# A change to a kernel

A Trainium2 kernel in raw Bass. Each change is traced through the code before it is run; then its result is given, and at the end why.

## The inputs

From the reference program:

~~~python
kernel_name = 'mk_prb_d1_jaxref_r8_eb7d6d'
~~~

The reference program's inputs, by name, type and shape:

~~~text
L0_attn_x: float32 [4, 1024, 128]
L0_attn_norm_g: float32 [128]
L0_attn_norm_b: float32 [128]
L0_attn_qw: float32 [128, 128]
L0_attn_kw: float32 [128, 128]
L0_attn_vw: float32 [128, 128]
L0_attn_ow: float32 [128, 128]
L0_attn_ob: float32 [128]
L0_attn_ffn_norm_g: float32 [128]
L0_attn_ffn_norm_b: float32 [128]
L0_attn_w1: float32 [256, 128]
L0_attn_b1: float32 [256]
L0_attn_w2: float32 [128, 256]
L0_attn_b2: float32 [128]
L0_ffn_wqkv: float32 [2, 128, 1536]
L0_ffn_q_scale: float32 [2, 64]
L0_ffn_k_scale: float32 [2, 64]
L0_ffn_wo: float32 [2, 512, 128]
L0_ffn_ln_g: float32 [2, 128]
L0_ffn_ln_b: float32 [2, 128]
L0_ffn_w1: float32 [2, 128, 682]
L0_ffn_b1: float32 [2, 682]
L0_ffn_w2: float32 [2, 341, 128]
L0_ffn_b2: float32 [2, 128]
~~~

## The kernel

This version passes the check below. Parts that the changes do not touch are left out, as marked.

~~~python
from contextlib import ExitStack
import concourse.bass as bass
import numpy as np
from concourse import mybir
F32 = mybir.dt.float32
BF16 = mybir.dt.bfloat16
ALU = mybir.AluOpType
ACT = mybir.ActivationFunctionType
AX = mybir.AxisListType
P = 128
NB = 4
T = 1024
NT = T // P
D = 128
RH, RD = 16, 8
BL = 32
NBL = P // BL
NG = 4
DEPTH = 2
H, DH = 8, 64
INNER = H * DH
WIN = 64
# ... lines 23 to 27 left out
C_ID, C_GRP, C_GQ, C_GK, C_BD, C_VM, C_CAUSAL = 0, 128, 256, 384, 512, 640, 768
C_HM = C_CAUSAL + BL
C_GM, C_SD = C_HM + NG, C_HM + 2 * NG
C_END = C_SD + 1
MASK_END = 3 * P + WIN
def constants():
# ... lines 34 to 66 left out
    before = (i[:WIN, None] <= i[None, :WIN])
# ... lines 68 to 74 left out
def need(eng, sem, value):
    if isinstance(value, int) and value <= 0:
        return
    eng.wait_ge(sem, value)
def program(nc, a, out):
    with ExitStack() as ctx:
        def sb(name, shape, dt=F32):
            return ctx.enter_context(nc.sbuf_tensor(name, shape, dt))
        def sem(name):
            return ctx.enter_context(nc.semaphore(name))
        cst = sb("cst", [P, C_END])
        ident = cst[:, C_ID:C_ID + P]
        group_avg = cst[:, C_GRP:C_GRP + P]
        causal = cst[:, C_CAUSAL:C_CAUSAL + BL]
        decay_q = cst[:, C_GQ:C_GQ + P]
        decay_k = cst[:, C_GK:C_GK + P]
        same_head = cst[:, C_BD:C_BD + P].rearrange("p (c n) -> p c n", c=NBL)
        value_mask = cst[:, C_VM:C_VM + BL].rearrange("p (h d) -> p h d", h=NG)
        place_mask = cst[:, C_HM:C_HM + NG]
        group_mask = cst[:, C_GM:C_GM + NG]
# ... lines 95 to 114 left out
        aT = sb("aT", [P, 8, P])
# ... lines 116 to 136 left out
        m1 = sb("m1", [P, 2, 2 * INNER])
# ... lines 138 to 146 left out
        prT = sb("prT", [P, H, P])
# ... lines 148 to 151 left out
        lmv = sb("lmv", [P, NB, 2])
        lbst = sb("lbst", [P, NB, 6])
        lvar = sb("lvar", [P, NB])
        lrs = sb("lrs", [P, NB])
        hn = sb("hn", [P, NB, D])
        hs = hn
# ... lines 158 to 160 left out
        xa = sb("xa", [P, NB, P])
        asq = sb("asq", [P, P])
        ass = sb("ass", [P, 2, 2])
        ars = sb("ars", [P, 2, 2])
        aqk = sb("aqk", [P, 2, 2, P])
        avm = sb("avm", [P, 2, NBL, P])
        aqkT = sb("aqkT", [P, 2, 2, P])
        araw = pr[:, :, :, :].rearrange("p u h n -> p (u h) n")[:, 0:8, :]
# ... lines 169 to 176 stand in the diff
        value_weights = aT[:, 2, :].rearrange("p (g h d) -> p g h d", g=NG, h=NG)
# ... lines 178 to 194 stand in the diff
        memset_done, mask_done = sem("memset_done"), sem("mask_done")
        xn_act, shift_done = sem("xn_act"), sem("shift_done")
        xst_done, st_done, var_done, rstd_done, xn_done, xnt_mm, xnt_ev, cs_done = (
# ... lines 198 to 200 left out
        gn = [{n: sem(f"gn{k}_{n}") for n in ("agg", "dve", "mm", "var", "rs", "done")} for k in range(2)]
        LS = {n: sem(n) for n in (
            "qk_mm", "v_mm", "sq_done", "ss_done", "mul_done", "max_ss", "rn_done", "add_done",
            "qkn_done", "t_mm", "t_ev", "v_ev", "s_mm", "mx_done", "sub_done", "exp_done",
            "pt_mm", "pt_ev", "o_mm", "rec_done", "o_done", "ot_mm", "ot_ev", "wo_mm", "xr_carried", "xr_done", "hs",
            "ln_mm", "ln_bst", "ln_st", "ln_eps", "ln_rs", "hn_done", "hnt_mm", "hnt_ev", "ag_mm", "gelu_done",
            "hf_done", "w2_mm", "x2_done")}
        h_ld = [sem(f"h_ld{b}") for b in range(NB)]
        v_top = [sem(f"v_top{b}") for b in range(NB)]
# ... lines 210 to 216 stand in the diff
        out_steps = out.rearrange("b (t p) d -> t p b d", p=P)
        block = ctx.enter_context(nc.Block())
        def need_apart(eng, sem, value):
            if isinstance(value, int):
                return need(eng, sem, value)
            register = eng.to_reg(value)
            eng.wait_ge(cst_ld, 32)
            eng.wait_ge(sem, register)
        def counted(eng, value):
            return value if isinstance(value, int) else eng.to_reg(value)
        def step_count(step):
            return NT * step[0] + step[1]
        def count(step, b):
            return NB * step_count(step) + b
# ... lines 231 to 236 left out
        def is_start(step):
            return step[0] == 0 and is_first(step)
# ... lines 239 to 256 left out
        def sp_shift(sp, step, b):
            src = xnT if step[0] == 0 else x2T
            for rows, back in ((slice(0, 64), 0), (slice(64, P), 1)):
                col0 = step[1] * P + 1 - back
# ... lines 261 to 314 left out
        def pool_slot(eng, new, old, ff, k):
# ... lines 316 to 322 left out
            if k == 0 and ff and ff[0] == 1:
                need_apart(eng, S["hs"], 2 * step_count(ff) + 2)
                if old:
# ... lines 326 to 334 stand in the diff
            block = block_tile(ff) if k == 2 else None
            if block is not None:
                for j in range(2):
                    eng.wait_ge(G["decayed"], 2 * block + j + 1)
                    eng.tensor_scalar(gg[:, j, :], gg[:, j, :], 1.0, 1.0, ALU.add, ALU.mult).then_inc(G["floor"], 1)
            if new:
                n = count(new, k)
# ... lines 342 to 344 left out
            if block is not None:
                for j in range(2):
                    eng.wait_ge(G["inverse"], 2 * block + j + 1)
                    eng.tensor_tensor(afh[:, j, :], afh[:, j, :], gg[:, j, :], ALU.mult).then_inc(G["silu"], 1)
        def pool_norm(eng, n, k):
            S = LS
            need_apart(eng, S["ss_done"], n + 1)
            eng.tensor_scalar(rn[:, k % 2, :], ss[:, k % 2, :], 1e-24, None, ALU.max).then_inc(S["max_ss"], 1)
            eng.wait_ge(S["max_ss"], n + 1)
            eng.tensor_tensor(rn[:, k % 2, :], rn[:, k % 2, :], half_neg[:, 0:2 * H], ALU.pow).then_inc(S["rn_done"], 1)
        def pool_ln(eng, step):
            S, ct = LS, step_count(step)
            need_apart(eng, S["ln_st"], NB * ct + NB)
            eng.tensor_scalar(lvar[:, :], lmv[:, :, 1], EPS, None, ALU.add).then_inc(S["ln_eps"], 1)
            eng.wait_ge(S["ln_eps"], ct + 1)
            eng.tensor_tensor(lrs[:, :], lvar[:, :], half_neg[:, 0:NB], ALU.pow).then_inc(S["ln_rs"], 1)
        def pool_add(eng, n, k):
            S = LS
            eng.wait_ge(S["mul_done"], 2 * n + 2)
            eng.tensor_tensor(m1[:, k % 2, :], m1[:, k % 2, :], m2[:, :], ALU.add).then_inc(S["add_done"], 1)
        def pool_scale(eng, n, k):
            S = LS
            eng.wait_ge(S["add_done"], n + 1)
            eng.wait_ge(S["rn_done"], n + 1)
            need(eng, S["t_mm"], 2 * (n - 1))
            eng.tensor_tensor(qkn[:, k % 2, :].rearrange("p (h d) -> p h d", d=DH),
                              m1[:, k % 2, :].rearrange("p (h d) -> p h d", d=DH),
                              rn[:, k % 2, :].unsqueeze(2).broadcast_to([P, 2 * H, DH]),
                              ALU.mult).then_inc(S["qkn_done"], 1)
        def pool_retention_norm(eng, t, b):
            n = 4 * t + b
            need_apart(eng, A["sqq"], 2 * n + 2)
            eng.tensor_scalar(ars[:, b % 2, :], ass[:, b % 2, :], 1e-24, None, ALU.max).then_inc(A["floor"], 1)
            eng.wait_ge(A["floor"], n + 1)
            eng.tensor_tensor(ars[:, b % 2, :], ars[:, b % 2, :], half_neg[:, 0:2], ALU.pow).then_inc(A["rs"], 1)
# ... lines 380 to 392 stand in the diff
            pool_state(eng, t)
        def pool_state(eng, t):
            eng.wait_ge(A["y_mm"], 4 * t + 4)
            eng.tensor_tensor(state[:, :, :], state[:, :, :], state_decay.unsqueeze(2).broadcast_to([P, NB, BL]),
# ... lines 397 to 403 stand in the diff
            need(eng, A["st_mm"], n - 1)
# ... lines 405 to 414 stand in the diff
            eng.tensor_tensor(grs[:, :], gtmp[:, 0, :], half_neg[:, 0:NB], ALU.pow).then_inc(g["rs"], 1)
        @block.gpsimd
        def _(eng):
            eng.memset(half_neg[:, :], -0.5).then_inc(memset_done, 1)
            eng.memset(state[:, :, :], 0.0).then_inc(memset_done, 1)
            eng.memset(avm[:, :, :, :], 0.0).then_inc(memset_done, 1)
            eng.memset(vx[:, :, :, :], 0.0).then_inc(memset_done, 1)
# ... lines 422 to 440 left out
            def rotary_table(l, g):
                eng.tensor_tensor(rope[l][:, :, g, :], tab[:, :, g, :],
                                  gain[l][:, g, :].unsqueeze(1).broadcast_to([P, NT, DH]),
                                  ALU.mult).then_inc(rope_done, 1)
                for s in range(2):
                    eng.tensor_tensor(rope[l][:, :, 2 + g, 32 * s:32 * s + 32], tab[:, :, 2 + g, 32 * s:32 * s + 32],
                                      gain[l][:, g, 32 - 32 * s:64 - 32 * s].unsqueeze(1).broadcast_to([P, NT, 32]),
                                      ALU.mult).then_inc(rope_done, 1)
# ... lines 449 to 463 left out
            place = (ACT.Gelu, ACT.Exp).index(function)
            eng.activation(warm[:, place:place + 1], half_neg[:, 0:1], function)
        def act_slot(eng, new, old, ff, k):
# ... lines 467 to 476 stand in the diff
                eng.wait_ge(S["t_mm"], 2 * m + 1)
                if not is_start(step):
                    eng.wait_ge(k_kept[b], 16 * step_count(step))
                eng.activation(kT[b][:, :, 0:P], pT[:, 512:1024].rearrange("p (c n) -> p c n", c=4), ACT.Copy).then_inc(S["t_ev"], 1)
                eng.wait_ge(S["t_mm"], 2 * m + 2)
                eng.activation(qT[:, :, :], pT[:, 0:512].rearrange("p (c n) -> p c n", c=4), ACT.Copy).then_inc(S["t_ev"], 1)
            if new:
                eng.wait_ge(S["v_mm"], n + 1)
                if not is_start(new):
                    eng.wait_ge(v_kept[k], 16 * step_count(new))
                eng.activation(vown[k][:, :, 0:DH], pV[:, :].rearrange("p (h d) -> p h d", h=H), ACT.Copy).then_inc(S["v_ev"], 1)
            weighted = at(new, old, k - 3)
            if weighted:
                eng.wait_ge(S["pt_mm"], weighted[2] + 1)
                eng.activation(prT[:, :, :], pT[:, :].rearrange("p (h n) -> p h n", h=H), ACT.Copy).then_inc(S["pt_ev"], 1)
            if k > 0:
                act_output(eng, old, k)
# ... lines 494 to 501 stand in the diff
                act_load_table(eng, ACT.Gelu)
                if ff[0] == 1:
                    eng.wait_ge(G["silu"], 2 * ff[1] + 2)
                act_gelu(eng, ff, 0)
            if new:
                eng.wait_ge(S["qk_mm"], n + 1)
                need(eng, S["ss_done"], n)
                eng.activation(sq[:, :], pQK[:, :], ACT.Square).then_inc(S["sq_done"], 1)
            if k == 0:
# ... lines 511 to 514 left out
                    act_gelu(eng, ff, 2)
                if ff and old:
# ... lines 517 to 533 stand in the diff
        def act_shift_residual(eng, step):
            S = LS
            eng.wait_ge(S["xr_done"], count(step, NB - 1) + 1)
            need(eng, S["hnt_mm"], step_count(step))
            eng.activation(hs[0:64, :, :], xr[0:64, :, 1:1 + P], ACT.Copy).then_inc(S["hs"], 1)
            eng.activation(hs[64:P, :, :], xr[64:P, :, 0:P], ACT.Copy).then_inc(S["hs"], 1)
        def act_exp(eng, b, n):
            eng.wait_ge(LS["sub_done"], n + 1)
            eng.activation(pr[:, b % 2, :, :], pr[:, b % 2, :, :], ACT.Exp).then_inc(LS["exp_done"], 1)
        def act_output(eng, step, b):
            if step:
                eng.wait_ge(LS["ot_mm"], count(step, b) + 1)
                bank = pV if b == 0 else pM
                eng.activation(oT[:, :, :], bank[:, :].rearrange("p (c n) -> p c n", c=4), ACT.Copy).then_inc(LS["ot_ev"], 1)
        def act_gelu(eng, step, k):
            S, l, ct, m = LS, step[0], step_count(step), CHUNKS[k][1]
            eng.wait_ge(S["ag_mm"], NC * ct + k + 1)
            if k >= 2:
# ... lines 552 to 596 stand in the diff
            for b in range(NB):
                eng.activation(xa[:, b, :], x1T[:, b, bass.ds(t * P, P)], ACT.Identity, bias=gsh[1][:, b:b + 1],
                               scale=gsc[1][:, b:b + 1]).then_inc(G["xa"], 1)
        def act_block_decay(eng, step, t):
            eng.wait_ge(LS["hf_done"], NC * step_count(step) + NC)
# ... lines 602 to 605 left out
        def _(eng):
# ... lines 607 to 621 left out
            for g, n in enumerate(("q_scale", "k_scale")):
                for l in range(DEPTH):
                    eng.dma_start(gain[l][:, g, :], a["L0_ffn_" + n][l:l + 1, :].broadcast_to([P, DH])).then_inc(gain_ld, 16)
# ... lines 625 to 630 left out
            for g in range(2):
                eng.wait_ge(awt_mm, g + 1)
                eng.activation(aT[:, 4 * g:4 * g + 4, :], pT[:, 512 * g:512 * g + 512].rearrange("p (k n) -> p k n", k=4),
                               ACT.Copy).then_inc(awt_ev, 1)
# ... lines 635 to 659 left out
        def dve_rotate(eng, step, k, weighted, ff=None, normed=None):
            S, (l, t), n = LS, step, count(step, k)
            qk = pQK[:, :].rearrange("p (g h d) -> p g h d", g=2, h=H)
# ... lines 663 to 665 left out
            def turn(m, src, by, shape, **sizes):
                eng.tensor_tensor(m.rearrange(shape, g=2, h=H, **sizes), src, by, ALU.mult).then_inc(S["mul_done"], 1)
            def turn_cos():
                need(eng, S["add_done"], n - 1)
                need(eng, S["qkn_done"], n - 1)
                turn(m1[:, k % 2, :], qk, cos, "p (g h d) -> p g h d", d=DH)
            def turn_sin():
                need(eng, S["add_done"], n)
                turn(m2[:, :], rot, sin, "p (g h s d) -> p g h s d", s=2, d=32)
            def sum_squares():
                need(eng, S["max_ss"], n - 1)
# ... lines 677 to 691 stand in the diff
                dve_hidden(eng, ff, 0)
            eng.wait_ge(S["sq_done"], n + 1)
# ... lines 694 to 696 left out
            if k == NB - 1 and l == 1 and normed:
                dve_ln(eng, normed)
            turn_cos()
# ... lines 700 to 705 stand in the diff
            sc = pS[:, :].rearrange("p (h n) -> p h n", h=H)
            eng.tensor_reduce(mx[:, :], sc, AX.X, ALU.max).then_inc(S["mx_done"], 1)
            eng.wait_ge(S["mx_done"], n + 1)
            eng.tensor_tensor(pr[:, b % 2, :, :], sc, mx[:, :].unsqueeze(2).broadcast_to([P, H, P]),
                              ALU.subtract).then_inc(S["sub_done"], 1)
        def dve_output(eng, n):
# ... lines 712 to 716 left out
            eng.tensor_tensor(o[:, :].rearrange("p (c g d) -> p g c d", g=2, d=DH), po[:, :, :, 0:DH],
                              rec[:, :, :].unsqueeze(3).broadcast_to([P, 2, 4, DH]), ALU.mult).then_inc(S["o_done"], 1)
        def dve_residual(eng, step, b):
# ... lines 720 to 722 left out
            if not is_start(step):
                eng.wait_ge(S["xr_carried"], step_count(step))
            eng.tensor_tensor(xr[:, b, 1:1 + P], (pV if b == 0 else pM)[:, 0:P], src[:, b, bass.ds(t * P + 1, P)],
                              ALU.add).then_inc(S["xr_done"], 1)
        def dve_slot(eng, new, old, ff, k):
            retain = k == NB - 1 and new and new[0] == 0
# ... lines 729 to 755 left out
            if k == 0 and old:
                if ff:
                    eng.wait_ge(LS["x2_done"], step_count(ff) + 1)
# ... lines 759 to 765 left out
        def dve_block_linear(eng, t):
            for j in range(2):
                eng.wait_ge(G["w1_mm"], 2 * t + j + 1)
                eng.tensor_scalar(afh[:, j, :], pQK[:, j * 512:(j + 1) * 512], c("b1a", j), None,
                                  ALU.add).then_inc(G["linear"], 1)
        def dve_block_inverse(eng, t):
            for j in range(2):
                eng.wait_ge(G["floor"], 2 * t + j + 1)
                eng.reciprocal(gg[:, j, :], gg[:, j, :]).then_inc(G["inverse"], 1)
        def dve_ln(eng, step):
# ... lines 776 to 782 stand in the diff
        def dve_ln_apply(eng, step):
# ... lines 784 to 790 stand in the diff
            m, pag = CHUNKS[k][1], ffn_banks[k]
            eng.wait_ge(S["gelu_done"], NC * ct + k + 1)
            eng.scalar_tensor_tensor(out=hf[0:m, k, :], in0=pag[0:m, 0:512], scalar=b1e[0:m, l, 0, k:k + 1],
                                     in1=gg[0:m, k % 2, :], op0=ALU.add, op1=ALU.mult).then_inc(S["hf_done"], 1)
        def dve_ffn_out(eng, step):
            S, (l, t), ct = LS, step, step_count(step)
            eng.wait_ge(S["w2_mm"], ct + 1)
            if l == 1:
                eng.wait_ge(G["blend"], t + 1)
            dst = x2T[:, :, bass.ds(t * P + 1, P)] if l == 0 else fin[:, :, :]
# ... lines 801 to 838 stand in the diff
                                     scalar=c("ob"), in1=xnT[:, :, bass.ds(t * P + 1, P)], op0=ALU.add,
                                     op1=ALU.add).then_inc(A["x1"], 1)
            eng.wait_ge(A["x1"], t + 1)
            for b in range(NB):
                eng.bn_stats(cbst[1][:, b, t, :], x1T[:, b, bass.ds(t * P, P)]).then_inc(A["cs"], 1)
# ... lines 844 to 852 left out
        def group_step(eng, k, value, ins):
            ins.then_inc(gn[k]["dve"], 1)
            eng.wait_ge(gn[k]["dve"], value)
        def dve_group_stats(eng, k):
            for b in range(NB):
                eng.bn_aggr(cmv[:, b, :], cbst[k][:, b, :, :]).then_inc(gn[k]["agg"], 1)
            eng.wait_ge(gn[k]["agg"], NB)
# ... lines 860 to 869 left out
        def dve_group_scale(eng, k, gain_col, bias_col):
            g = gn[k]
            eng.wait_ge(g["rs"], 1)
            group_step(eng, k, 7, eng.tensor_scalar(gsc[k][:, :], grs[:, :], gain_col, None, ALU.mult))
            group_step(eng, k, 8, eng.tensor_tensor(gtmp[:, 1, :], gst[:, 0, :], gsc[k][:, :], ALU.mult))
            eng.tensor_scalar(gsh[k][:, :], gtmp[:, 1, :], -1.0, bias_col, ALU.mult, ALU.add).then_inc(g["done"], 1)
# ... lines 876 to 962 left out
        def pe_scores(eng, step, b, n):
# ... lines 964 to 979 left out
            for j in range(4):
                for g in range(2):
                    r = slice(64 * g, 64 * g + 64)
                    col0 = g * 512 + j * P
# ... lines 984 to 1000 left out
        def pe_values(eng, b, n, turned):
# ... lines 1002 to 1008 left out
            for i in range(H):
                g, j = i // 4, i % 4
                for w in range(2):
                    col0 = g * 512 + j * (DH + 1)
                    mm = eng.matmul(pS[64 * w:64 * w + 64, col0:col0 + DH + 1], prT[:, i, 64 * w:64 * w + 64],
                                    (vown if w else vmix)[b][:, 2 * j + g, :], start=(j == 0), stop=True,
                                    skip_group_check=True)
            mm.then_inc(S["o_mm"], 1)
        def pe_turn_output(eng, n, bank=pM):
            S = LS
            eng.wait_ge(S["o_done"], n + 1)
# ... lines 1020 to 1023 left out
        def pe_wo(eng, l, n, bank=pM):
# ... lines 1025 to 1028 left out
        def pe_slot(eng, new, old, ff, k):
# ... lines 1030 to 1038 left out
            if new:
                l, n = new[0], count(new, k)
                eng.wait_ge(h_ld[k], 32 * step_count(new) + 32)
                need(eng, S["v_ev"], n)
                if k == 1 and old:
# ... lines 1044 to 1049 stand in the diff
                eng.wait_ge(G["xa"], 4 * block + 4)
                for j in range(2):
                    eng.matmul(pQK[:, j * 512:(j + 1) * 512], aT[:, 4 + j, :], xa[:, :, :], start=True,
# ... lines 1053 to 1057 left out
            if k == 0 and ff:
                ct = step_count(ff)
                eng.wait_ge(S["hn_done"], NB * ct + NB)
                for b in range(NB):
                    mm = eng.transpose(pM[:, b * P:(b + 1) * P], hn[:, b, :], ident)
                mm.then_inc(S["hnt_mm"], 1)
            if k > 0 and old:
                if k == 1 and ff:
                    eng.wait_ge(S["x2_done"], step_count(ff) + 1)
# ... lines 1067 to 1074 stand in the diff
            if new:
                need(eng, S["mul_done"], 2 * n)
                if block is not None:
                    eng.wait_ge(G["linear"], 2 * block + 2)
                for g in range(2):
                    mm = eng.matmul(pQK[:, g * 512:(g + 1) * 512], hT[:, k, :], wqkv[:, l, g * 512:(g + 1) * 512],
                                    start=True, stop=True)
# ... lines 1082 to 1088 stand in the diff
                if old:
                    if new:
                        eng.wait_ge(S["v_ev"], n + 1)
                    pe_turn_output(eng, count(old, 0), pV)
# ... lines 1093 to 1103 left out
            if k == 1 and block_ffn:
                eng.wait_ge(S["x2_done"], NT + ff[1] + 1)
                if old:
                    eng.wait_ge(S["xr_done"], count(old, 1) + 1)
                for b in range(NB):
                    mm = eng.transpose(pM[:, b * P:(b + 1) * P], fin[:, b, :], ident)
                mm.then_inc(G["fin_mm"], 1)
            if k == NB - 1 and old and not (new and new[0] == 0):
                pe_ln(eng, old)
        def pe_ln(eng, step):
# ... lines 1114 to 1120 stand in the diff
            for k in chunks:
                lo, m = CHUNKS[k]
                if k == 0:
                    eng.wait_ge(S["hnt_ev"], ct + 1)
                    if weighted:
                        eng.wait_ge(S["pt_ev"], weighted[2] + 1)
# ... lines 1127 to 1134 left out
        def pe_block_out(eng, t):
            eng.wait_ge(G["silu"], 2 * t + 2)
            for j in range(2):
                eng.matmul(pM[:, :], aT[:, 6 + j, :], afh[:, j, :], start=(j == 0), stop=False)
        def pe_ffn_out(eng, step, other):
            S, l, ct = LS, step[0], step_count(step)
            for k, (lo, m) in enumerate(CHUNKS):
                if k == NC - 1:
                    other()
                eng.wait_ge(S["hf_done"], NC * ct + k + 1)
# ... lines 1145 to 1229 stand in the diff
        def pe_group_norm(eng, k):
            eng.wait_ge(gn[k]["dve"], 3)
            eng.matmul((pM, pV)[k][:, 0:2 * NB], group_avg, cst2[:, :, :], start=True, stop=True).then_inc(gn[k]["mm"], 1)
# ... lines 1233 to 1293 left out
~~~

## The check

Each version is built for the chip and then run in the instruction-level simulator with its race detector on. The run must end, and the outputs must be finite and agree with the reference within bounds. A version can fail by a data race, a semaphore race, a deadlock, NaN or inf, wrong values, a read of memory that it has not written, or a refusal by the build. The simulator fills memory that was never written with NaN and refuses most reads of bytes that still belong to an earlier tile.

## Change 1, to the kernel above

~~~diff
--- before.py
+++ after.py
@@ -169,8 +169,7 @@
         state = sb("state", [P, NB, BL])
         vx = sb("vx", [P, 2, NBL, P])
         kx = hidden[:, 0:2 * INNER].rearrange("p (u c j n) -> p u c j n", u=2, c=NBL, j=NG)
-        qx = prT[:, :, :].rearrange("p h n -> p (h n)").rearrange("p (u c g n) -> p u c g n", u=2, c=NBL, g=NG)
-        sm = m1[:, 0, :].rearrange("p (u c g n) -> p u c g n", u=2, c=NBL, g=NG)
+        sm = m1[:, 0, :].rearrange("p (u g c n) -> p u g c n", u=2, c=NBL, g=NG)
         before = sb("before", [P, NB, NBL, BL])
         ayT = gg[:, 0, :]
         afh = avm[:, :, :, :].rearrange("p u c n -> p u (c n)")
@@ -178,17 +177,17 @@
         fin = aqk[:, :, :, :].rearrange("p u g n -> p (u g) n")
         xs = sb("xs", [P, NB, D])
         osb = aqkT[:, :, :, :].rearrange("p u g n -> p (u g) n")
-        pQK = ctx.enter_context(nc.psum_tensor("pQK", [P, 1024], F32))
+        pQS = ctx.enter_context(nc.psum_tensor("pQS", [P, 2048], F32))
+        pQK, pS = pQS[:, 0:1024], pQS[:, 1024:2048]
         pV = ctx.enter_context(nc.psum_tensor("pV", [P, 512], F32))
         pT = ctx.enter_context(nc.psum_tensor("pT", [P, 1024], F32))
-        pS = ctx.enter_context(nc.psum_tensor("pS", [P, 1024], F32))
         pM = ctx.enter_context(nc.psum_tensor("pM", [P, 512], F32))
         ffn_banks = (pT, pS, pT)
         xn_banks = (pM, pV)
-        qkv_banks = (pV[:, :], pT[:, 512:1024])
-        pY = pS[:, 512:1024]
-        def score_bank(b):
-            return pQK[:, 512 * (b % 2):512 * (b % 2) + 512]
+        head_scores = pQS[:, :].rearrange("p (g n) -> p g n", g=NG)[:, :, 0:P].rearrange("p g (c n) -> p g c n", c=NBL)
+        pKV = pT[:, 768:768 + P]
+        def ln_bank(step):
+            return pV if step[0] == 0 and step[1] + 1 < NT else pM
         x_ld = [[sem(f"x_ld{h}_{b}") for b in range(NB)] for h in range(2)]
         cst_ld, tab_ld, aw_ld, wqkv_ld, w1_ld, w_ld, gain_ld, col_ld = (
             sem(n) for n in ("cst_ld", "tab_ld", "aw_ld", "wqkv_ld", "w1_ld", "w_ld", "gain_ld", "col_ld"))
@@ -210,7 +209,7 @@
         v_kept = [sem(f"v_kept{b}") for b in range(NB)]
         k_kept = [sem(f"k_kept{b}") for b in range(NB)]
         A = {n: sem(f"a_{n}") for n in (
-            "xa", "qkv_mm", "sqq", "v", "floor", "rs", "qk", "t_mm", "t_ev", "vx_mm", "vx", "kx", "qx", "st_mm", "sm",
+            "xa", "qkv_mm", "raw", "sqq", "v", "floor", "rs", "qk", "t_ev", "vx_mm", "vx", "kx", "st_mm", "sm",
             "kv_mm", "kvm", "y_mm", "yt", "faded", "state", "ow_mm", "x1", "cs")}
         G = {n: sem(f"g_{n}") for n in ("xa", "w1_mm", "linear", "decayed", "floor", "inverse", "silu", "blend", "fin_mm", "xs", "osb", "out")}
         x_steps = a["L0_attn_x"].rearrange("b (t p) d -> t p b d", p=P)
@@ -326,9 +325,16 @@
                     eng.wait_ge(S["xr_carried"], step_count(old))
                 eng.tensor_tensor(xr[:, :, 1:1 + P], xr[:, :, 1:1 + P], x1T[:, :, bass.ds(ff[1] * P, P)],
                                   ALU.add).then_inc(G["blend"], 1)
-            retain = k == NB - 1 and new and new[0] == 0
-            if retain:
+            if k == 2 and new and new[0] == 0:
+                n = count(new, k)
+                pool_norm(eng, n, k)
                 pool_retention_norm(eng, new[1], 0)
+                pool_add(eng, n, k)
+                return
+            if k == NB - 1 and new and new[0] == 0:
+                pool_retention_norm(eng, new[1], 1)
+                pool_place_keys(eng, new[1], 0)
+                pool_scale(eng, count(new, 2), 2)
                 return
             if old and k == NB - 1:
                 pool_ln(eng, old)
@@ -380,13 +386,13 @@
         def pool_retention(eng, t, old):
             last = NB - 1
             n = count((0, t), last)
-            pool_retention_norm(eng, t, 1)
-            for b in range(NB):
-                pool_mask_qk(eng, t, b)
-                if b + 2 < NB:
-                    pool_retention_norm(eng, t, b + 2)
+            pool_place_keys(eng, t, 1)
+            pool_retention_norm(eng, t, 2)
+            pool_retention_norm(eng, t, 3)
+            pool_place_keys(eng, t, 2)
             if old:
                 pool_ln(eng, old)
+            pool_place_keys(eng, t, 3)
             pool_norm(eng, n, last)
             pool_add(eng, n, last)
             pool_scale(eng, n, last)
@@ -397,7 +403,7 @@
                               ALU.mult).then_inc(A["faded"], 1)
             eng.wait_ge(A["faded"], t + 1)
             eng.tensor_tensor(state[:, :, :], state[:, :, :], before[:, :, NBL - 1, :], ALU.add).then_inc(A["state"], 1)
-        def pool_mask_qk(eng, t, b):
+        def pool_place_keys(eng, t, b):
             n = 4 * t + b
             shape = [P, NBL, NG, BL]
             eng.wait_ge(A["t_ev"], n + 1)
@@ -405,10 +411,6 @@
             eng.tensor_tensor(kx[:, b % 2, :, :, :],
                               aqkT[:, b % 2, 1, :].rearrange("p (c n) -> p c n", c=NBL).unsqueeze(2).broadcast_to(shape),
                               place_mask.unsqueeze(1).unsqueeze(3).broadcast_to(shape), ALU.mult).then_inc(A["kx"], 1)
-            need(eng, A["y_mm"], n - 1)
-            eng.tensor_tensor(qx[:, b % 2, :, :, :],
-                              aqkT[:, b % 2, 0, :].rearrange("p (c n) -> p c n", c=NBL).unsqueeze(2).broadcast_to(shape),
-                              group_mask.unsqueeze(1).unsqueeze(3).broadcast_to(shape), ALU.mult).then_inc(A["qx"], 1)
         def pool_group_norm(eng, k):
             g = gn[k]
             eng.wait_ge(g["var"], 1)
@@ -467,10 +469,7 @@
             S = LS
             if new:
                 n = count(new, k)
-            if k == NB - 1 and new and new[0] == 0:
-                if is_start(new):
-                    eng.wait_ge(gn[0]["done"], 1)
-                act_retention_in(eng, new[1])
+            retained = new[1] if new and new[0] == 0 else None
             turned = at(new, old, k - 2)
             if turned:
                 step, b, m = turned
@@ -494,8 +493,11 @@
             if ff and k == 0:
                 eng.wait_ge(S["hnt_mm"], step_count(ff) + 1)
                 eng.activation(hnT[:, :], pM[:, :], ACT.Copy).then_inc(S["hnt_ev"], 1)
-            if k == NB - 1 and new and new[0] == 0:
-                act_retention_project(eng, new[1], 0)
+            if k == 2 and retained == 0:
+                eng.wait_ge(gn[0]["done"], 1)
+                act_retention_in(eng, 0)
+            if k >= 2 and retained is not None:
+                act_retention_keep(eng, retained, k - 2)
             if k == 0 and turned:
                 act_exp(eng, b, m)
             if k == 0 and ff:
@@ -517,17 +519,17 @@
                     act_load_table(eng, ACT.Exp)
                 if block_tile(ff) is not None:
                     act_block_in(eng, block_tile(ff))
-            if k == NB - 1 and new and new[0] == 0:
-                act_retention_project(eng, new[1], 1)
-            else:
+            if k < NB - 1 or retained is None:
                 if old and k == NB - 1:
                     act_shift_residual(eng, old)
                 if k > 0 and turned:
                     act_exp(eng, b, m)
+            if k == 1 and retained:
+                act_retention_in(eng, retained)
             if k == 1 and block_tile(ff) is not None:
                 act_block_decay(eng, ff, block_tile(ff))
         def act_retention_in(eng, t):
-            need_apart(eng, A["vx_mm"], 4 * t)
+            need_apart(eng, A["qkv_mm"], 4 * t)
             for b in range(NB):
                 eng.activation(xa[:, b, :], xnT[:, b, bass.ds(t * P + 1, P)], ACT.Identity, bias=gsh[0][:, b:b + 1],
                                scale=gsc[0][:, b:b + 1]).then_inc(A["xa"], 1)
@@ -552,45 +554,45 @@
                 eng.wait_ge(S["hf_done"], NC * ct + k - 1)
             eng.activation(gg[0:m, k % 2, :], ffn_banks[k][0:m, 512:1024], ACT.Gelu,
                            bias=b1e[0:m, l, 1, k:k + 1]).then_inc(S["gelu_done"], 1)
-        def act_retention_project(eng, t, b):
+        def act_retention_keep(eng, t, b):
             n = 4 * t + b
-            bank = qkv_banks[b % 2]
             eng.wait_ge(A["qkv_mm"], n + 1)
-            need(eng, A["rs"], n - 1)
-            for g in range(2):
-                need(eng, A["sqq"], 2 * n + g)
-                eng.activation(asq[:, :], bank[:, g * P:(g + 1) * P], ACT.Square,
-                               accum_out=ass[:, b % 2, g:g + 1]).then_inc(A["sqq"], 1)
             need(eng, A["kv_mm"], n - 1)
+            eng.activation(aqk[:, b % 2, :, :], pV[:, 0:2 * P].rearrange("p (g n) -> p g n", g=2),
+                           ACT.Copy).then_inc(A["raw"], 1)
             for c_ in range(NBL):
                 rows = slice(0, (c_ + 1) * BL)
-                copied = eng.activation(avm[rows, b % 2, c_, :], bank[rows, 2 * P:3 * P], ACT.Copy)
+                copied = eng.activation(avm[rows, b % 2, c_, :], pV[rows, 2 * P:3 * P], ACT.Copy)
             copied.then_inc(A["v"], 1)
+        def act_retention_turned(eng, t, b):
+            eng.wait_ge(A["kv_mm"], 4 * t + b + 1)
+            eng.activation(aqkT[:, b % 2, :, :], pT[:, 512:768].rearrange("p (g n) -> p g n", g=2),
+                           ACT.Copy).then_inc(A["t_ev"], 1)
         def act_place_values(eng, t, b):
             n = 4 * t + b
-            eng.wait_ge(A["vx_mm"], n + 1)
+            eng.wait_ge(A["vx_mm"], t + 1)
             need(eng, A["y_mm"], n - 1)
             for j in range(NG):
                 rows = slice(BL * j, BL * j + BL)
                 placed = eng.activation(vx[rows, b % 2, :, :].rearrange("p c (g h d) -> p (c g) h d", g=NG, h=NG)[:, :, j, :],
-                                        pT[rows, 0:P].rearrange("p (m d) -> p m d", d=RD), ACT.Copy)
+                                        pT[rows, b * P:(b + 1) * P].rearrange("p (m d) -> p m d", d=RD), ACT.Copy)
             placed.then_inc(A["vx"], 1)
         def act_retention(eng, t, old):
-            for k in range(NB):
-                n = 4 * t + k
-                eng.wait_ge(A["t_mm"], n + 1)
-                need(eng, A["qx"], n - 1)
-                eng.activation(aqkT[:, k % 2, :, :], pM[:, 0:256].rearrange("p (g n) -> p g n", g=2),
-                               ACT.Copy).then_inc(A["t_ev"], 1)
-                if k == 0:
-                    act_exp(eng, 1, count((0, t), 1))
-                act_place_values(eng, t, k)
-                if k + 2 < NB:
-                    act_retention_project(eng, t, k + 2)
-                if k == 0 and old:
-                    act_shift_residual(eng, old)
+            act_retention_turned(eng, t, 0)
+            act_place_values(eng, t, 0)
+            act_retention_turned(eng, t, 1)
+            act_retention_keep(eng, t, 2)
+            if old:
+                act_shift_residual(eng, old)
+            act_place_values(eng, t, 1)
+            act_retention_keep(eng, t, 3)
+            act_exp(eng, 1, count((0, t), 1))
+            act_retention_turned(eng, t, 2)
+            act_place_values(eng, t, 2)
+            act_retention_turned(eng, t, 3)
+            act_place_values(eng, t, 3)
             eng.wait_ge(A["y_mm"], 4 * t + 4)
-            eng.activation(ayT, pY, ACT.Copy).then_inc(A["yt"], 1)
+            eng.activation(ayT, pM[:, :], ACT.Copy).then_inc(A["yt"], 1)
         def act_block_in(eng, t):
             eng.wait_ge(gn[1]["done"], 1)
             need(eng, G["w1_mm"], 2 * t)
@@ -677,15 +679,17 @@
                 eng.tensor_reduce(ss[:, k % 2, :], sq[:, :].rearrange("p (h d) -> p h d", d=DH), AX.X,
                                   ALU.add).then_inc(S["ss_done"], 1)
             if k == NB - 1 and l == 0:
-                dve_retention_qk(eng, t, 0)
+                dve_retention_scale(eng, t, 0)
+                dve_retention_squares(eng, t, 1)
+                eng.wait_ge(S["sq_done"], n + 1)
+                turn_cos()
                 if normed:
                     dve_residual(eng, normed, k)
-                eng.wait_ge(S["sq_done"], n + 1)
-                turn_cos()
+                turn_sin()
+                dve_retention_scale(eng, t, 1)
                 if weighted:
                     dve_output(eng, weighted[2])
-                dve_retention_qk(eng, t, 1)
-                turn_sin()
+                dve_block_sums(eng, t, 0)
                 sum_squares()
                 return
             if ff:
@@ -700,6 +704,8 @@
             if ff:
                 dve_hidden(eng, ff, 1)
             turn_sin()
+            if k == 2 and l == 0:
+                dve_retention_squares(eng, t, 0)
         def dve_scores(eng, b, n):
             S = LS
             eng.wait_ge(S["s_mm"], n + 1)
@@ -776,7 +782,7 @@
             S, ct = LS, step_count(step)
             eng.wait_ge(S["ln_mm"], ct + 1)
             for b in range(NB):
-                eng.bn_stats(lbst[:, b, :], pM[:, b * D:(b + 1) * D]).then_inc(S["ln_bst"], 1)
+                eng.bn_stats(lbst[:, b, :], ln_bank(step)[:, b * D:(b + 1) * D]).then_inc(S["ln_bst"], 1)
             need_apart(eng, S["ln_bst"], NB * ct + NB)
             for b in range(NB):
                 eng.bn_aggr(lmv[:, b, :], lbst[:, b, :]).then_inc(S["ln_st"], 1)
@@ -784,7 +790,7 @@
             S, ct = LS, step_count(step)
             eng.wait_ge(S["ln_rs"], ct + 1)
             for b in range(NB):
-                eng.tensor_scalar(hn[:, b, :], pM[:, b * D:(b + 1) * D], lmv[:, b, 0:1], lrs[:, b:b + 1],
+                eng.tensor_scalar(hn[:, b, :], ln_bank(step)[:, b * D:(b + 1) * D], lmv[:, b, 0:1], lrs[:, b:b + 1],
                                   ALU.subtract, ALU.mult).then_inc(S["hn_done"], 1)
         def dve_hidden(eng, step, k):
             S, l, ct = LS, step[0], step_count(step)
@@ -801,38 +807,49 @@
             bias = c("b2") if l == 0 else c("b2sum")
             eng.scalar_tensor_tensor(out=dst, in0=pM[:, :].rearrange("p (b n) -> p b n", b=NB), scalar=bias,
                                      in1=xr[:, :, 1:1 + P], op0=ALU.add, op1=ALU.add).then_inc(S["x2_done"], 1)
-        def dve_retention_qk(eng, t, b):
+        def dve_retention_squares(eng, t, b):
             n = 4 * t + b
-            eng.wait_ge(A["rs"], n + 1)
-            eng.wait_ge(A["v"], n + 1)
-            need(eng, A["kv_mm"], n - 1)
+            eng.wait_ge(A["raw"], n + 1)
+            need(eng, A["floor"], n - 1)
+            for g in range(2):
+                need(eng, A["sqq"], 2 * n + g)
+                eng.scalar_tensor_tensor(out=asq[:, :], in0=aqk[:, b % 2, g, :], scalar=1.0, in1=aqk[:, b % 2, g, :],
+                                         op0=ALU.mult, op1=ALU.mult, accum_out=ass[:, b % 2, g:g + 1]).then_inc(A["sqq"], 1)
+        def dve_retention_scale(eng, t, b):
+            eng.wait_ge(A["rs"], 4 * t + b + 1)
             for g, dec in enumerate((decay_q, decay_k)):
-                eng.scalar_tensor_tensor(out=aqk[:, b % 2, g, :], in0=qkv_banks[b % 2][:, g * P:(g + 1) * P],
-                                         scalar=ars[:, b % 2, g:g + 1], in1=dec, op0=ALU.mult,
-                                         op1=ALU.mult).then_inc(A["qk"], 1)
-        def dve_retention(eng, t, old):
-            eng.wait_ge(LS["qkn_done"], 4 * t + 3)
-            for k in range(NB + 1):
-                if k > 0:
-                    dve_block_scores(eng, t, k - 1)
-                if k < NB:
-                    n = 4 * t + k
-                    eng.wait_ge(A["kv_mm"], n + 1)
-                    need(eng, A["state"], t)
-                    eng.tensor_tensor(before[:, k, :, :], pS[:, 0:P].rearrange("p (c n) -> p c n", c=NBL),
-                                      same_head, ALU.mult).then_inc(A["kvm"], 1)
-                if k + 2 < NB:
-                    dve_retention_qk(eng, t, k + 2)
-                if k == NB - 1 and old:
-                    dve_ln(eng, old)
+                eng.scalar_tensor_tensor(out=aqk[:, b % 2, g, :], in0=aqk[:, b % 2, g, :], scalar=ars[:, b % 2, g:g + 1],
+                                         in1=dec, op0=ALU.mult, op1=ALU.mult).then_inc(A["qk"], 1)
+        def dve_block_sums(eng, t, b):
+            n = 4 * t + b
+            eng.wait_ge(A["kv_mm"], n + 1)
+            eng.wait_ge(A["t_ev"], n + 1)
+            need(eng, A["state"], t)
+            eng.tensor_tensor(before[:, b, :, :], pKV.rearrange("p (c n) -> p c n", c=NBL), same_head,
+                              ALU.mult).then_inc(A["kvm"], 1)
         def dve_block_scores(eng, t, b):
             n = 4 * t + b
             eng.wait_ge(A["st_mm"], n + 1)
             need(eng, A["y_mm"], n - 1)
-            eng.tensor_tensor(sm[:, b % 2, :, :, :],
-                              score_bank(b).rearrange("p (c g n) -> p c g n", c=NBL, g=NG),
-                              causal.unsqueeze(1).unsqueeze(1).broadcast_to([P, NBL, NG, BL]),
+            if b == 0:
+                eng.wait_ge(LS["qkn_done"], 4 * t + 3)
+            eng.tensor_tensor(sm[:, b % 2, :, :, :], head_scores,
+                              causal.unsqueeze(1).unsqueeze(1).broadcast_to([P, NG, NBL, BL]),
                               ALU.mult).then_inc(A["sm"], 1)
+        def dve_retention(eng, t, old):
+            dve_retention_squares(eng, t, 2)
+            dve_block_sums(eng, t, 1)
+            dve_block_scores(eng, t, 0)
+            dve_retention_scale(eng, t, 2)
+            dve_retention_squares(eng, t, 3)
+            dve_block_scores(eng, t, 1)
+            dve_retention_scale(eng, t, 3)
+            dve_block_sums(eng, t, 2)
+            if old:
+                dve_ln(eng, old)
+            dve_block_scores(eng, t, 2)
+            dve_block_sums(eng, t, 3)
+            dve_block_scores(eng, t, 3)
         def dve_retention_out(eng, t):
             eng.wait_ge(A["ow_mm"], t + 1)
             eng.scalar_tensor_tensor(out=x1T[:, :, bass.ds(t * P, P)], in0=pS[:, 0:512].rearrange("p (b n) -> p b n", b=NB),
@@ -1044,6 +1061,10 @@
                     eng.wait_ge(S["xr_done"], count(old, 0) + 1)
                 if new == (1, 0) and k == NB - 1:
                     eng.wait_ge(gn[1]["dve"], 4)
+                if k == 0 and ff and ln_bank(ff) is pV:
+                    eng.wait_ge(S["hn_done"], NB * step_count(ff) + NB)
+                if k == NB - 1 and l == 0:
+                    eng.wait_ge(A["v"], 4 * new[1] + 1)
                 eng.matmul(pV[:, :], hT[:, k, :], wqkv[:, l, 1024:1536], start=True, stop=True).then_inc(S["v_mm"], 1)
             if block is not None:
                 need(eng, S["mul_done"], 2 * n if new else 0)
@@ -1067,8 +1088,9 @@
                 if k == 2 and block_ffn:
                     eng.wait_ge(G["osb"], ff[1] + 1)
                 pe_turn_output(eng, count(old, k))
-            if k == NB - 1 and new and new[0] == 0:
-                pe_retention_project(eng, new[1], 0)
+            if k >= 2 and new and new[0] == 0:
+                eng.wait_ge(S["v_ev"], n + 1)
+                pe_retention_project(eng, new[1], k - 2)
             if new == (1, 0) and k == 2:
                 eng.wait_ge(S["v_ev"], n + 1)
                 pe_group_norm(eng, 1)
@@ -1082,7 +1104,8 @@
                 mm.then_inc(S["qk_mm"], 1)
             if k == NB - 1 and new and new[0] == 0:
                 eng.wait_ge(S["pt_ev"], 4 * new[1] + 1)
-                pe_retention_project(eng, new[1], 1)
+                pe_block_values(eng, new[1])
+                pe_retention_turn(eng, new[1], 0)
             if k == 0:
                 if ff:
                     pe_hidden(eng, ff, (0, 1), turned, weighted)
@@ -1114,7 +1137,7 @@
             S = LS
             eng.wait_ge(S["hs"], 2 * step_count(step) + 2)
             for b in range(NB):
-                mm = eng.transpose(pM[:, b * P:(b + 1) * P], hs[:, b, :], ident)
+                mm = eng.transpose(ln_bank(step)[:, b * P:(b + 1) * P], hs[:, b, :], ident)
             mm.then_inc(S["ln_mm"], 1)
         def pe_hidden(eng, step, chunks, turned, weighted):
             S, l, ct = LS, step[0], step_count(step)
@@ -1145,85 +1168,87 @@
                 mm = eng.matmul(pM[:, :], w2[0:m, l, k, :], hf[0:m, k, :], start=(k == 0 and l == 0), stop=(k == NC - 1))
             mm.then_inc(S["w2_mm"], 1)
         def pe_retention_project(eng, t, b):
+            eng.wait_ge(A["xa"], 4 * t + b + 1)
+            need(eng, A["v"], 4 * t + b)
+            eng.matmul(pV[:, 0:3 * P], xa[:, b, :], aT[:, 0:3, :], start=True, stop=True).then_inc(A["qkv_mm"], 1)
+        def pe_retention_turn(eng, t, b):
+            n = 4 * t + b
+            eng.wait_ge(A["qk"], 2 * n + 2)
+            need(eng, A["kvm"], n)
+            for g in range(2):
+                eng.transpose(pT[:, 512 + g * P:512 + (g + 1) * P], aqk[:, b % 2, g, :], ident)
+            eng.wait_ge(A["v"], n + 1)
+            for g in range(NG):
+                cols = slice(BL * g, BL * g + BL)
+                mm = eng.matmul(pKV[cols, :].rearrange("p (c n) -> p c n", c=NBL), aqk[:, b % 2, 1, cols],
+                                avm[:, b % 2, :, cols], start=True, stop=True)
+            mm.then_inc(A["kv_mm"], 1)
+        def pe_retention(eng, t, old):
+            if old:
+                eng.wait_ge(LS["xr_done"], count(old, NB - 1) + 1)
+            pe_retention_project(eng, t, 2)
+            pe_retention_turn(eng, t, 1)
+            pe_block_scores(eng, t, 0)
+            pe_block_history(eng, t, 0)
+            pe_retention_project(eng, t, 3)
+            pe_block_output(eng, t, 0)
+            pe_block_scores(eng, t, 1)
+            pe_retention_turn(eng, t, 2)
+            pe_block_history(eng, t, 1)
+            pe_block_output(eng, t, 1)
+            if old:
+                eng.wait_ge(A["v"], 4 * t + 4)
+                pe_ln(eng, old)
+            pe_block_scores(eng, t, 2)
+            pe_retention_turn(eng, t, 3)
+            pe_block_history(eng, t, 2)
+            pe_block_output(eng, t, 2)
+            pe_block_scores(eng, t, 3)
+            pe_block_history(eng, t, 3)
+            pe_block_output(eng, t, 3)
+        def pe_block_values(eng, t):
+            for b in range(NB):
+                for c_ in range(NBL):
+                    for j in range(NG):
+                        col0 = b * P + c_ * BL
+                        mm = eng.matmul(pT[BL * j:BL * j + BL, col0:col0 + BL], xa[:, b, c_ * BL:(c_ + 1) * BL],
+                                        value_weights[:, :, j, :], start=True, stop=True)
+            mm.then_inc(A["vx_mm"], 1)
+        def pe_block_scores(eng, t, b):
             n = 4 * t + b
             if b == 0:
-                eng.wait_ge(A["xa"], 4 * t + 4)
-                eng.wait_ge(LS["v_ev"], 4 * t + 4)
-            need(eng, A["qk"], 2 * (n - 1))
-            eng.matmul(qkv_banks[b % 2][:, 0:3 * P], xa[:, b, :], aT[:, 0:3, :], start=True,
-                       stop=True).then_inc(A["qkv_mm"], 1)
-        def pe_retention(eng, t, old):
-            eng.wait_ge(LS["pt_ev"], 4 * t + 1)
-            if old:
-                eng.wait_ge(LS["xr_done"], count(old, NB - 1) + 1)
-            for k in range(NB + 1):
-                if k < NB:
-                    n = 4 * t + k
-                    eng.wait_ge(A["qk"], 2 * n + 2)
-                    need(eng, A["t_ev"], n)
-                    for g in range(2):
-                        mm = eng.transpose(pM[:, g * P:(g + 1) * P], aqk[:, k % 2, g, :], ident)
-                    mm.then_inc(A["t_mm"], 1)
-                if k > 0:
-                    pe_block_scores(eng, t, k - 1)
-                if k + 2 < NB:
-                    pe_retention_project(eng, t, k + 2)
-                if k == NB - 1 and old:
-                    eng.wait_ge(A["t_ev"], 4 * t + 4)
-                    pe_ln(eng, old)
-                if k < NB:
-                    pe_block_values(eng, t, k)
-                    pe_block_sums(eng, t, k)
-                if k > 0:
-                    pe_block_output(eng, t, k - 1)
-        def pe_block_values(eng, t, b):
-            need(eng, A["vx"], 4 * t + b)
+                eng.wait_ge(LS["mul_done"], 8 * t + 8)
+                eng.wait_ge(LS["o_done"], 4 * t + 1)
+            eng.wait_ge(A["kx"], n + 1)
+            need(eng, A["sm"], n)
             for c_ in range(NBL):
-                for j in range(NG):
-                    mm = eng.matmul(pT[BL * j:BL * j + BL, c_ * BL:(c_ + 1) * BL], xa[:, b, c_ * BL:(c_ + 1) * BL],
-                                    value_weights[:, :, j, :], start=True, stop=True)
-            mm.then_inc(A["vx_mm"], 1)
-        def pe_block_sums(eng, t, b):
-            if b == 0:
-                eng.wait_ge(LS["o_done"], 4 * t + 1)
-            need(eng, A["kvm"], 4 * t + b)
-            for g in range(NG):
-                cols = slice(BL * g, BL * g + BL)
-                mm = eng.matmul(pS[cols, 0:P].rearrange("p (c n) -> p c n", c=NBL), aqk[:, b % 2, 1, cols],
-                                avm[:, b % 2, :, cols], start=True, stop=True)
-            mm.then_inc(A["kv_mm"], 1)
-        def pe_block_output(eng, t, b):
-            n = 4 * t + b
+                for g in range(NG):
+                    rows = slice(BL * g, BL * g + BL)
+                    mm = eng.matmul(head_scores[:, g, c_, :], kx[rows, b % 2, c_, :, :],
+                                    aqkT[rows, b % 2, 0, c_ * BL:(c_ + 1) * BL], start=True, stop=True)
+            mm.then_inc(A["st_mm"], 1)
+        def pe_block_history(eng, t, b):
             need(eng, A["state"], t)
             for g in range(NG):
                 rows = slice(BL * g, BL * g + BL)
-                eng.matmul(pY[rows, b * P:(b + 1) * P].rearrange("p (c n) -> p c n", c=NBL), state[:, b, :],
-                           qx[:, b % 2, :, g, :], start=True, stop=False, skip_group_check=True)
-            eng.wait_ge(A["kvm"], n + 1)
+                eng.matmul(pM[rows, b * P:(b + 1) * P], state[rows, b, :], aqkT[rows, b % 2, 0, :], start=True, stop=False,
+                           skip_group_check=True)
+            eng.wait_ge(A["kvm"], 4 * t + b + 1)
             for c_ in range(1, NBL):
                 for g in range(NG):
                     rows, col0 = slice(BL * g, BL * g + BL), b * P + c_ * BL
-                    eng.matmul(pY[rows, col0:col0 + BL], before[:, b, c_ - 1, :], qx[:, b % 2, c_, g, :], start=False,
-                               stop=False, skip_group_check=True)
+                    eng.matmul(pM[rows, col0:col0 + BL], before[rows, b, c_ - 1, :],
+                               aqkT[rows, b % 2, 0, c_ * BL:(c_ + 1) * BL], start=False, stop=False, skip_group_check=True)
+        def pe_block_output(eng, t, b):
+            n = 4 * t + b
             eng.wait_ge(A["vx"], n + 1)
             eng.wait_ge(A["sm"], n + 1)
             for c_ in range(NBL):
                 for g in range(NG):
                     rows, col0 = slice(BL * g, BL * g + BL), b * P + c_ * BL
-                    mm = eng.matmul(pY[rows, col0:col0 + BL], vx[:, b % 2, c_, rows], sm[:, b % 2, c_, g, :],
+                    mm = eng.matmul(pM[rows, col0:col0 + BL], vx[:, b % 2, c_, rows], sm[:, b % 2, g, c_, :],
                                     start=False, stop=True, skip_group_check=True)
             mm.then_inc(A["y_mm"], 1)
-        def pe_block_scores(eng, t, b):
-            n = 4 * t + b
-            if b == 0:
-                eng.wait_ge(LS["mul_done"], 8 * t + 8)
-            eng.wait_ge(A["kx"], n + 1)
-            eng.wait_ge(A["qx"], n + 1)
-            need(eng, A["sm"], n - 1)
-            for c_ in range(NBL):
-                mm = eng.matmul(score_bank(b)[:, c_ * P:(c_ + 1) * P], kx[:, b % 2, c_, :, :], qx[:, b % 2, c_, :, :],
-                                start=True, stop=True)
-            mm.then_inc(A["st_mm"], 1)
         def pe_retention_out(eng, t):
             eng.wait_ge(A["yt"], t + 1)
             eng.matmul(pS[:, 0:512], aT[:, 3, :], ayT[:, :], start=True, stop=True).then_inc(A["ow_mm"], 1)
~~~

### Trace

1. Hunks in order.
- `qx` (alias of `prT`) goes; `sm` becomes `(u g c n)`.
- `pQK` and `pS` become halves of a 4-bank `pQS`; `head_scores` puts group g in bank g; `pKV = pT[:, 768:896]`; `ln_bank` picks `pV` or `pM`; `qkv_banks`, `pY`, `score_bank` go.
- Semaphores: `raw` added; `t_mm`, `qx` of `A` removed.
- Pool: new branches at k==2 and k==3; `pool_retention` reordered; the `qx` product removed.
- ACT: `act_retention_in` moves to k==1 or 2 and waits on `qkv_mm`; `act_retention_keep` copies `pV` to `aqk`, `avm`; `act_retention_turned` copies `pT[:, 512:768]` to `aqkT`; `ayT` read from `pM`.
- DVE: squares and scale work on `aqk` in SBUF; `dve_block_sums` reads `pKV`; LN reads `ln_bank`.
- PE: new `pV` waits; projection into `pV`; transposes into `pT`; values for all b in one go; scores and history become matmuls on 32-row slices; y accumulates in `pM`.

2. PSUM total: `pQS` 4 banks, `pV` 1, `pT` 2, `pM` 1, giving 8, the full count.

3. Operand legality. In `pe_block_scores`, `kx[rows, ...]` and `aqkT[rows, ...]` both start at partition 32g, K=32, M=128, output from partition 0. In `pe_block_history`, operands and output all start at 32g, tile (32g, 32g). The Trainium skill, "TensorE: Matmul & The Clock Gate", allows tile positions 0/32/64/96 matching the operands' start partitions. `dve_retention_squares` has two SBUF inputs, both from partition 0; scale likewise. Whether the builder accepts `accum_out` on `scalar_tensor_tensor`, the Trainium skill does not say.

4. Row tiles and banks: do two row tiles write one bank at once? The Trainium skill, "PSUM — Partial Sum Buffer", says writes from different row tiles of one tiling mode into one bank and quadrant collide.
- Scores: row tile g writes `head_scores[:, g, ...]`, columns 512g to 512g+127, bank g only. Each bank has one row tile.
- History: row tile g writes `pM[rows, ...]`, quadrant g only. One bank, four quadrants, one row tile each.
- `pe_block_output` follows with full-row matmuls into the same quadrants, another tiling mode, and matmuls complete in program order.
No bank and quadrant pair gets two row tiles of one mode. A checker stricter than the quadrant rule would flag the history matmuls; that is the residual risk.

5. `pV` sequence for t. PE: v(k=2), project 0, v(k=3), project 1, project 2, project 3, `pe_ln`.
- project 0 waits `v_ev` n+1 (n=4t+2) and `need(v, 4t)`.
- v(k=3) waits `A["v"], 4t+1`, raised on the last `avm` copy of keep 0, after the `aqk` copy in ACT's FIFO.
- project 1 waits `v_ev` 4t+4 and `v` 4t+1; project 2 `v` 4t+2; project 3 `v` 4t+3; `pe_ln` `v` 4t+4.
- Next v(k=0) waits `hn_done` when `ln_bank(ff) is pV`. For t=0 no LN sits there, and turn 3 waited on `v` 4.
- `old` at new=(0,t) is (0,t-1), so `ln_bank` is `pV` for t-1=0..6; (0,7) is normed through the k==3 `pe_ln` into `pM`, as before.
Every writer of `pV` has its reader's wait.

6. `pT` bank 0. `pe_block_values` waits `pt_ev` 4t+1, the whole-`pT` read for weighted m=4t. It finishes all b before `vx_mm` reaches t+1, which the four `act_place_values` wait on. The next writer of bank 0 comes after `pe_block_output(3)`, which waited `vx` 4t+4. The old per-b wait on `vx` has nothing left to guard.

7. `pT` bank 1 holds both transposes and `pKV`: do ACT and DVE read it together? ACT waits `kv_mm` n+1; `dve_block_sums` waits `kv_mm` n+1 and `t_ev` n+1, so DVE follows ACT. Turn n+1 has `need(kvm, n+1)`, after both reads. The transposes use columns 512 to 767, and the kv matmuls' `start=True` clears bits only. After turn 3, `pe_block_history(3)` waits `kvm` 4t+4 before the next step reuses the bank.

8. `aqk` and `avm` slots. Keep n waits `kv_mm` n-1, turn n-2 complete, which itself waited `qk` 2n-2. Squares wait `raw` n+1; pool norm waits `sqq` 2n+2; scale waits `rs` n+1. `ass` slot reuse: `need(floor, n-1)`. `ars` slot reuse: norm n follows squares n, raw n, turn n-2, scale n-2. For t=0, b=0: `sqq` 0 skipped, then 1; `rs` 1; `qk` 2. For t=7, b=3: n=31, `sqq` 62, 63, `rs` 32, `qk` 64. Counts agree.

9. `aqkT` slot, whose `need(qx, n-1)` wait went away; PE now reads it directly. Turned 2 waits `kv_mm` of turn 2, issued after scores 0 and history 0, so those matmuls are complete. Scores 0 waited `kx` 4t+1, so pool's read of slot 0 is done. Turn 3 follows scores 1 and history 1. For b=0,1 the previous step's matmuls precede turn 0. The alias `osb` belongs to layer 1.

10. `xa`: does `need_apart(qkv_mm, 4t)` cover `pe_block_values(t-1)`? PE order is values(t-1), turn 0, project 2, ..., project 3; `qkv_mm` 4t is project 3, a later matmul. In-order completion closes it. Values(t) follows project 0 and 1, which wait only `xa` 4t+2, while it reads b=2,3. ACT writes all four at k==1 (k==2 for t=0), before keep 0, and v(k=3) waited `v` 4t+1. The order holds through that wait.

11. Score banks. Scores 0 waits `mul_done` 8t+8 and `o_done` 4t+1 (DVE reads of `pQK`, `pS`); ACT's `Square` of `pQK` precedes `turn_cos` through `sq_done`. Scores n waits `need(sm, n)`, the DVE read of n-1. `sm` aliases `m1[:, 0]`; `qkn_done` 4t+3 is pool's scale of slot 2, still waited for at b==0.

12. `pM` as y accumulator. `xr_done` for the last old residual precedes history 0. History b starts each quadrant with `start=True` over all 128 columns, then adds. The next `start=True` is history b+1, after output b finished. ACT reads after `y_mm` 4t+4. The wait before the next write of `pM` is the one on `yt` in `pe_retention_out`, whose call lies in lines left out.

13. Values. `qx` masked queries to rows of group g over a 128-row contraction; slicing rows 32g..32g+31 gives the same sum, provided `group_mask` is that indicator, whose construction is left out. `sm[:, u, g, c_, :]` matches the `(g c n)` write.

14. Deadlock. At k==2: PE project 0, `qk_mm`; ACT keep 0, `Square`; DVE sums, rotates, squares 0; pool norm, retention norm 0, add. At k==3: DVE scale 0, squares 1 (keep 1 needs `kv_mm` 4t, old); pool norm 1 needs `sqq` 8t+4, place keys 0 needs turn 0, which needs scale 0; DVE scale 1 gets `rs`. Block sums 0 needs ACT turned 0, the first retention call. Then keep 2 needs project 2 (`v` 4t+2) and turn 0; turn 1 needs `kvm` 4t+1. Pool place keys 1 precedes norm 2; scores 0 needs only `kx` 4t+1, `qkn_done` 4t+3. Scale 2, turn 2, turned 2, keys 2 chain forward; keep 3 precedes turned 2, feeding norm 3. `pool_ln` follows `dve_ln`, after `hs` from ACT. Pool's LN call once skipped at k==2 was k==3 only. No cycle appears.

15. Weighing. No printed line leaves an access unordered or a wait unreachable. The riskiest new accesses are the row-tile history matmuls into `pM`, separated by `rows` into quadrants, and the shared bank 1 of `pT`, closed by `eng.wait_ge(A["t_ev"], n + 1)`. The forecast is a pass, with a bank conflict as the runner-up.

Verdict before the run: it passes the check (chance of passing: 66 in 100).

### Result

The version passed the check.

## Why change 1 passed

A near version failed with a data race:

~~~text
PsumBankConflict: PSUM bank conflict (core 0): Activation READ(pT) and the earlier PE WRITE(pT) both use PSUM bank 6, partitions 0-31, and nothing orders them: the earlier instruction is PE instruction #198 and engine Activation is only synchronized with PE instructions through #197.
Prior Instruction I-6547 :  PE Matmult wait:S[a_v]>=1 out=[dt.float32@pT_set+768:[[1024, 32], [1, 128]]] in=[dt.float32@avm_set:[[1024, 128], [128, 4], [1, 32]], dt.float32@aqk_set+128:[[512, 128], [1, 32]]] start_tensor_calc=True stop_tensor_calc=True tile_size=(128, 32) tile_position=(0, 0) 
[cut]
~~~

From that version to this one:

~~~diff
--- before.py
+++ after.py
@@ -210,5 +210,5 @@
         k_kept = [sem(f"k_kept{b}") for b in range(NB)]
         A = {n: sem(f"a_{n}") for n in (
-            "xa", "qkv_mm", "raw", "sqq", "v", "floor", "rs", "qk", "t_mm", "t_ev", "vx_mm", "vx", "kx", "st_mm", "sm",
+            "xa", "qkv_mm", "raw", "sqq", "v", "floor", "rs", "qk", "t_ev", "vx_mm", "vx", "kx", "st_mm", "sm",
             "kv_mm", "kvm", "y_mm", "yt", "faded", "state", "ow_mm", "x1", "cs")}
         G = {n: sem(f"g_{n}") for n in ("xa", "w1_mm", "linear", "decayed", "floor", "inverse", "silu", "blend", "fin_mm", "xs", "osb", "out")}
@@ -566,5 +566,5 @@
             copied.then_inc(A["v"], 1)
         def act_retention_turned(eng, t, b):
-            eng.wait_ge(A["t_mm"], 4 * t + b + 1)
+            eng.wait_ge(A["kv_mm"], 4 * t + b + 1)
             eng.activation(aqkT[:, b % 2, :, :], pT[:, 512:768].rearrange("p (g n) -> p g n", g=2),
                            ACT.Copy).then_inc(A["t_ev"], 1)
@@ -1177,6 +1177,5 @@
             need(eng, A["kvm"], n)
             for g in range(2):
-                mm = eng.transpose(pT[:, 512 + g * P:512 + (g + 1) * P], aqk[:, b % 2, g, :], ident)
-            mm.then_inc(A["t_mm"], 1)
+                eng.transpose(pT[:, 512 + g * P:512 + (g + 1) * P], aqk[:, b % 2, g, :], ident)
             eng.wait_ge(A["v"], n + 1)
             for g in range(NG):
~~~

The weak place is the second bank of `pT`. It now holds both the transposed q and k (columns 512 to 767) and `pKV = pT[:, 768:768 + P]`. The Trainium skill, "PSUM — Partial Sum Buffer", states the rule: two engines on one bank and quadrant at once collide, even at disjoint columns.

`pe_retention_turn` issues two transposes and then four kv matmuls into that bank. In `act_retention_turned`, `eng.wait_ge(A["kv_mm"], 4 * t + b + 1)` holds the ACT read until the last of the six completes, since matmuls complete in program order. `dve_block_sums` then waits on `t_ev`, and the next turn on `kvm`, so the three engines take the bank one after another.

The near version waited on `t_mm`, raised after the transposes, which left the kv matmuls unordered against the read. The message names that pair: Activation READ(pT) against I-6547, writing `pT_set+768` from `avm` and `aqk`, partitions 0-31, the g=0 matmul. ACT was synchronized through #197 and the write is #198.

In the original kernel the `t_mm` wait was enough, because the transposes went to `pM` and the sums to `pS`, different banks. Neither version was run on a chip.

The trace in hindsight. Step 7 decided it by putting ACT, DVE and the next turn in sequence on bank 1 of `pT`. It gave ACT's `kv_mm` wait but did not test ACT's read against the same turn's kv matmuls; step 15 credited the `t_ev` wait, while the near run shows `kv_mm` guarding ACT against PE's write.

One clause is false as written: step 14 says scores 0 needs only `kx` 4t+1 and `qkn_done` 4t+3. At `b == 0`, `pe_block_scores` also waits on `mul_done` 8t+8 and `o_done` 4t+1, as step 11 has it, and the `qkn_done` wait is in `dve_block_scores`. The run ended, so the step's conclusion held. 

Steps 12 and 13 rested on left-out lines (the call of `pe_retention_out`, which has the next `pM` wait, and `group_mask`), and steps 6 and 14 on unprinted call order. The pass settles the `accum_out` doubt of step 3 for the build, and the doubts of steps 4, 12 and 13 for the simulator; on the chip these are not run.

To carry over. When a change packs two matmul outputs into one PSUM bank, check that each ACT or DVE reader waits for the last PE write into that bank and quadrant, not just for the write of its own columns, unless PE holds that later write until the reader is done.
